# A change to a kernel

A Trainium2 kernel in raw Bass. Each change is traced through the code before it is run; then its result is given, and at the end why.

## The inputs

From the reference program:

~~~python
kernel_name = 'mk_sandwich_d1_jaxref_r2_2a031b'
~~~

The reference program's inputs, by name, type and shape:

~~~text
L0_attn_x: float32 [4, 2048, 512]
L0_attn_Wq: float32 [512, 512]
L0_attn_bq: float32 [512]
L0_attn_Wk: float32 [512, 512]
L0_attn_bk: float32 [512]
L0_attn_Wv: float32 [512, 512]
L0_attn_bv: float32 [512]
L0_attn_Wo: float32 [512, 512]
L0_attn_bo: float32 [512]
L0_ffn_weight: float32 [512, 512]
L0_ffn_bias: float32 [512]
L0_ffn_so_conv_w: float32 [128, 4]
L0_ffn_so_conv_b: float32 [128]
L0_ffn_so_gamma: float32 [128]
L0_ffn_so_beta: float32 [128]
L0_ffn_so_lin_w: float32 [512, 128]
L0_ffn_so_lin_b: float32 [512]
L0_ffn_si_conv_w: float32 [128, 4]
L0_ffn_si_conv_b: float32 [128]
L0_ffn_si_gamma: float32 [128]
L0_ffn_si_beta: float32 [128]
L0_ffn_si_lin_w: float32 [512, 128]
L0_ffn_si_lin_b: float32 [512]
~~~

## The kernel

This version passes the check below. Parts that the changes do not touch are left out, as marked.

~~~python
from contextlib import ExitStack
import numpy as np
import concourse.bass as bass
from concourse import mybir
F32 = mybir.dt.float32
F16 = mybir.dt.float16
ALU = mybir.AluOpType
ACT = mybir.ActivationFunctionType
AX = mybir.AxisListType
P = 128
B, S, D = 4, 2048, 512
G = D // 4
C = D // P
TILES = S // P
GROUP = 4
GROUPS = TILES // GROUP
TOPK = 32
EPS = 1e-5
NEG = 10000.0
W_SCALE = 2.0 ** 8
A_SCALE = 2.0 ** 5
P_SCALE = 2.0 ** 13
QKV_DOWN = A_SCALE / (W_SCALE * W_SCALE)
S_SCALE = 1.0 / (A_SCALE * A_SCALE * float(np.sqrt(np.float32(D))))
Y_DOWN = 1.0 / P_SCALE
O_DOWN = 1.0 / (A_SCALE * W_SCALE)
L_DOWN = 1.0 / (A_SCALE * W_SCALE)
FF_SCALE = W_SCALE * W_SCALE
SIDE = 8
def chunks_of(t):
    return t // GROUP + 1
CHUNKS = sum(chunks_of(t) for t in range(TILES))
def chunk_index(t, j):
    return sum(chunks_of(u) for u in range(t)) + j
class Signal:
    def __init__(self, sem, per_round, late=0, step=1):
        self.sem, self.per, self.late, self.step = sem, per_round, late, step
    def prime(self, eng):
        eng.sem_inc(self.sem, (self.per - self.late) * self.step)
    def at(self, r, i):
        return r * (self.per * self.step) + (self.per + i + 1) * self.step
def layer_block(nc, x, wqkvo, bqk, bv, bo, ffw, ffb, linw, linb, convw, chan, ident, negid, mask, out):
    ctx = ExitStack()
    with ctx:
        def sem(name):
            return ctx.enter_context(nc.semaphore(name))
        def sig(name, per, late=0, step=1):
            return Signal(sem(name), per, late, step)
        x1_d = nc.dram_tensor("x1_scratch", [(B + 1) * TILES + GROUP, P, D], F32, kind="Internal").ap()
        h2_d = nc.dram_tensor("h2_scratch", [(B + 1) * TILES, P, D], F32, kind="Internal").ap()
        xc_d = nc.dram_tensor("xc_scratch", [(B + 1) * TILES, P, 2 * P], F32, kind="Internal").ap()
        x_t = x.rearrange("b (t p) d -> (b t) p d", p=P)
        out_t = out.rearrange("b (t p) d -> (b t) p d", p=P)
        psum = ctx.enter_context(nc.psum_tensor("psum", [P, 8, 512], F32))
        T_BANK = [psum[:, n, :] for n in (0, 1)]
        M_BANK = [psum[:, n, :] for n in (2, 3, 4, 5)]
        Y_BANK = [psum[:, n, :] for n in (6, 7)]
        def keep(name, shape, dt):
            return ctx.enter_context(nc.sbuf_tensor(name, shape, dt))
        idn = keep("idn", [P, P], F32)
# ... lines 61 to 63 left out
        with ExitStack() as actx:
            def sa(name, shape, dt):
                return actx.enter_context(nc.sbuf_tensor(name, shape, dt))
# ... lines 67 to 101 left out
            ve2 = sa("ve2", [P, 1], F32)
            rs2 = sa("rs2", [P, 2, 2], F32)
            st3 = sa("st3", [P, 6], F32)
            mv3 = sa("mv3", [P, 2, 2], F32)
            ve3 = sa("ve3", [P, 1], F32)
            rs3 = sa("rs3", [P, 2, 1], F32)
        with ExitStack() as bctx:
            def sc(name, shape, dt):
                return bctx.enter_context(nc.sbuf_tensor(name, shape, dt))
            fw = sc("fw", [P, 2, C, D], F16)
            lw = sc("lw", [P, 2, 2, D], F16)
            lb = sc("lb", [2, 2, D], F16)
            lb_raw = sc("lb_raw", [1, 2, D], F32)
            lb_half = sc("lb_half", [1, 2, 2, D], F16)
            ones = sc("ones", [2, P], F16)
            ffb_b = sc("ffb_b", [P, D], F32)
            nid = sc("nid", [P, P], F16)
            wstage = sc("wstage", [P, C, D], F32)
            lstage = sc("lstage", [P, 2, D], F32)
            bn_mv = sc("bn_mv", [P, 2, 2], F32)
            bn_ve = sc("bn_ve", [P, 2], F32)
            bn_sc = sc("bn_sc", [P, 2], F32)
            bn_bi = sc("bn_bi", [P, 2], F32)
            xcg = sc("xcg", [P, 2, GROUP, 2, P], F32)
            xa = sc("xa", [P, GROUP, 2, P], F32)
            xaT = sc("xaT", [P, 2, 2, GROUP, 2, P], F16)
            h2 = sc("h2", [P, 4, D], F32)
            x1 = sc("x1", [P, 4, D], F32)
            h2T = sc("h2T", [P, 2, 2, C, P], F16)
            xsT = sc("xsT", [P, 2, 2, C, P], F16)
# ... lines 132 to 186 left out
        def transposes_of(i):
            return [s for s in attention_steps(i) if s[0] in ("hT", "pT", "yT")]
# ... lines 189 to 192 left out
        T_ITEMS = len(t_items)
        assert T_ITEMS % 2 == 0 and len(m_items) % 4 == 0
        t_tail = t_items[t_place["hT", 0]:]
        def t_at(signal, b, step, back=0):
            early = step[0] == "hT" and step[1] < GROUP
            return signal.at(b, t_place[step] - back - (T_ITEMS if early else 0))
# ... lines 199 to 256 left out
        def t_bank(step):
            return T_BANK[t_place[step] % 2]
        def m_bank(step):
            return M_BANK[m_place[step] % 4]
# ... lines 261 to 272 left out
        def wait_apart(eng, signal, value):
            eng.wait_ge(signal.sem, value)
            eng.sem_inc(passed, 1)
        with nc.Block() as block:
            @block.sync
            def _(sp):
                for s in signals_of["sp"]:
                    s.prime(sp)
                sp.dma_start(idn[:], ident).then_inc(const_in, 16)
                for dst, src in ((bqk_s[:], bqk), (bv_b[:], bv)):
                    sp.dma_start(dst, src).then_inc(bias_in, 16)
                w_stage = v[:].rearrange("p h t n -> p (h t n)").bitcast(F32).rearrange("p (w c n) -> p w c n", w=4, c=C)
                def load_x(b, g):
# ... lines 286 to 300 left out
                def row(d, b, t):
                    return d[bass.ds(b * TILES + (TILES + t), 1)].rearrange("o p n -> (o p) n")
                def store_x1(b, t):
                    sp.wait_ge(x1_ok.sem, x1_ok.at(b, t))
                    sp.dma_start(row(x1_d, b, t), xr[:, t % 4, :]).then_inc(x1_out[t % 4].sem, 16)
                def store_h2(b, t):
                    sp.wait_ge(h2_ok.sem, h2_ok.at(b, t))
                    sp.dma_start(row(h2_d, b, t), hb[:, t % 2, :]).then_inc(h2_out[t % 2].sem, 16)
                def store_xc(b, t):
                    sp.wait_ge(x_ev.sem, x_ev.at(b, t))
                    sp.dma_start(row(xc_d, b, t), xcT[:, t % 2].rearrange("p r n -> p (r n)")) \
                        .then_inc(xc_out[t % 2].sem, 16)
                def late_stores(b, g):
                    if g == 0:
                        store_x1(b, -1)
                    if g < 3:
                        store_h2(b, g - 3)
# ... lines 318 to 321 left out
                for dst, src in ((chan_s[:], chan), (bo_b[:], bo), (cw_b[:], convw), (mask_s[:], mask)):
                    sp.dma_start(dst, src).then_inc(const_in, 16)
                sp.wait_ge(setup_pool, 2)
                sp.dma_start(h2_d[TILES - GROUP], hb[:, 0, :]).then_inc(row_out, 16)
# ... lines 326 to 358 left out
                def three(outp, n, total, stat, mov):
                    for k, (a, c) in enumerate(((0, 0), (0, 1), (1, 0))):
                        mm = nc.tensor.matmul(outp, stat(a), mov(c), start=(n == 0 and k == 0),
                                              stop=(n == total - 1 and k == 2))
                    return mm
                def take_t(b, step):
                    pe.wait_ge(t_lo.sem, t_at(t_lo, b, step, 2))
                    return t_bank(step)
# ... lines 367 to 378 left out
                def conv_transposes(b, t, bank):
                    pe.wait_ge(xc_ok.sem, xc_ok.at(b, 2 * t + 1))
                    for r in range(2):
                        mm = nc.tensor.transpose(bank[:, P * r:P * (r + 1)], xcs[:, t % 2, P * r:P * (r + 1)], idn[:])
                    mm.then_inc(x_ps.sem, 1)
# ... lines 384 to 473 left out
            def _(act):
# ... lines 475 to 477 left out
                def weight_hi(w):
                    act.wait_ge(w_in[w], 16)
                    nc.scalar.activation(w_hi[:, w], w_stage[:, w], ACT.Copy, scale=W_SCALE).then_inc(setup_act, 1)
                def hi_half(b, step, dst, scale):
                    act.wait_ge(t_ps.sem, t_at(t_ps, b, step))
                    src = t_bank(step)[:, 0:dst.shape[-1]] if len(dst.shape) == 2 else t_bank(step).rearrange("p (c n) -> p c n", c=C)
                    nc.scalar.activation(dst, src, ACT.Copy, scale=scale).then_inc(t_hi.sem, 1)
                def hi_h(b, t):
                    j = t % GROUP
                    hi_half(b, ("hT", t), hT[(t // GROUP) % 2][:, 0, :, P * j:P * (j + 1)], W_SCALE)
                def relu_kq(b, g, kind, c):
# ... lines 489 to 496 left out
                    nc.scalar.activation(dst[:, 0, c, 512 * g:512 * (g + 1)], m_bank(step), ACT.Relu, bias=bias,
                                         scale=QKV_DOWN).then_inc(kq_ev.sem, 1)
                def hi_v(b, t):
                    act.wait_ge(v_ev.sem, v_ev.at(b, t))
                    nc.scalar.activation(v[:, 0, t, :], raw[:, t % 2, :], ACT.Relu).then_inc(v_hi.sem, 1)
                def relu_o(b, t):
                    act.wait_ge(o_ev.sem, o_ev.at(b, t))
                    nc.scalar.activation(ob[:, t % 2, :], ob[:, t % 2, :], ACT.Relu).then_inc(relu_ok.sem, 1)
                def normed(b, t):
                    act.wait_ge(rs2_ok.sem, rs2_ok.at(b, t))
                    nc.scalar.activation(ob[:, t % 2, :], ob[:, t % 2, :], ACT.Identity, bias=rs2[:, t % 2, 1:2],
                                         scale=rs2[:, t % 2, 0:1]).then_inc(n_ok.sem, 1)
                def conv_out(b, t):
                    act.wait_ge(x_ps.sem, x_ps.at(b, t))
# ... lines 511 to 577 left out
            def _(dve):
# ... lines 579 to 581 left out
                def weight_lo(n, w):
                    dve.wait_ge(setup_act, n + 1)
                    nc.vector.scalar_tensor_tensor(w_lo[:, w], w_stage[:, w], W_SCALE, w_hi[:, w], ALU.mult, ALU.subtract) \
                        .then_inc(setup_dve, 1)
                def lo_half(b, step, dst, hi, scale):
                    dve.wait_ge(t_hi.sem, t_at(t_hi, b, step))
                    src = t_bank(step)[:, 0:dst.shape[-1]] if len(dst.shape) == 2 else t_bank(step).rearrange("p (c n) -> p c n", c=C)
                    nc.vector.scalar_tensor_tensor(dst, src, scale, hi, ALU.mult, ALU.subtract).then_inc(t_lo.sem, 1)
                def lo_h(b, t):
                    j, h = t % GROUP, hT[(t // GROUP) % 2]
                    lo_half(b, ("hT", t), h[:, 1, :, P * j:P * (j + 1)], h[:, 0, :, P * j:P * (j + 1)], W_SCALE)
                def ln_stats(b, g, j):
                    dve.wait_ge(xg_in[j].sem, xg_in[j].at(b, g))
                    nc.vector.bn_stats(st1[:, j, :], xg[:, j, :]).then_inc(ln_stat.sem, 1)
                    wait_apart(dve, ln_stat, ln_stat.at(b, GROUP * g + j))
                    nc.vector.bn_aggr(mv1[:, g % 2, j, :], st1[:, j, :]).then_inc(ln_mv.sem, 1)
                def ln_norm(b, g):
                    dve.wait_ge(ln_rs.sem, ln_rs.at(b, g))
                    for j in range(GROUP):
                        nc.vector.tensor_scalar(xg[:, j, :], xg[:, j, :], mv1[:, g % 2, j, 0:1], rs1[:, g % 2, j:j + 1],
                                                ALU.subtract, ALU.mult).then_inc(hn_ok.sem, 1)
                def lo_kq(b, g, kind, c):
                    n = 8 * g + 4 * kind + c
                    dst = (kT, qT)[kind][:, :, c, 512 * g:512 * (g + 1)]
                    dve.wait_ge(kq_ev.sem, kq_ev.at(b, n))
                    nc.vector.tensor_tensor(dst[:, 1], raw[:, n % 2, :], dst[:, 0], ALU.subtract).then_inc(kq_lo.sem, 1)
                def bias_v(b, g, j):
                    t = GROUP * g + j
# ... lines 610 to 616 left out
                def lo_v(b, t):
                    dve.wait_ge(v_hi.sem, v_hi.at(b, t))
                    nc.vector.scalar_tensor_tensor(v[:, 1, t, :], raw[:, t % 2, :], 0.0, v[:, 0, t, :], ALU.max, ALU.subtract) \
                        .then_inc(v_lo.sem, 1)
                def bias_o(b, t):
                    dve.wait_ge(o_ps.sem, o_ps.at(b, t))
                    dve.wait_ge(x1_ok.sem, x1_ok.at(b, t - 2))
                    nc.vector.scalar_tensor_tensor(ob[:, t % 2, :], m_bank(("o", t)), O_DOWN, bo_b[:], ALU.mult, ALU.add) \
                        .then_inc(o_ev.sem, 1)
                def attention_stats(b, t):
                    dve.wait_ge(relu_ok.sem, relu_ok.at(b, t))
                    nc.vector.bn_stats(st2[:], ob[:, t % 2, :]).then_inc(st2_ok.sem, 1)
                    wait_apart(dve, st2_ok, st2_ok.at(b, t))
                    nc.vector.bn_aggr(mv2[:, t % 2, :], st2[:]).then_inc(mv2_ok.sem, 1)
# ... lines 631 to 635 left out
                def second_norm(b, t):
# ... lines 637 to 639 left out
                    nc.vector.tensor_scalar(hb[:, t % 2, :], xr[:, t % 4, :], mv3[:, t % 2, 0:1], rs3[:, t % 2, 0:1],
                                            ALU.subtract, ALU.mult).then_inc(h2_ok.sem, 1)
                def convolution(b, t, r):
                    dve.wait_ge(h2_ok.sem, h2_ok.at(b, t))
                    dve.wait_ge(xc_ok.sem, xc_ok.at(b, 2 * t + r - 1))
                    nc.vector.tensor_tensor(prod[:], hb[:, t % 2, :], cw_b[:, r, :], ALU.mult).then_inc(pr_ok.sem, 1)
                    dve.wait_ge(pr_ok.sem, pr_ok.at(b, 2 * t + r))
                    dve.wait_ge(x_ps.sem, x_ps.at(b, t - 2))
# ... lines 648 to 767 left out
            def _(pool):
                for s in signals_of["pool"]:
                    s.prime(pool)
                nc.gpsimd.memset(expo[:], -0.5).then_inc(setup_pool, 1)
                def ln_scale(b, g):
                    wait_apart(pool, ln_mv, ln_mv.at(b, GROUP * g + GROUP - 1))
                    nc.gpsimd.tensor_scalar(ve1[:], mv1[:, g % 2, :, 1], EPS, None, ALU.add).then_inc(ln_ve.sem, 1)
                    pool.wait_ge(ln_ve.sem, ln_ve.at(b, g))
                    nc.gpsimd.tensor_tensor(rs1[:, g % 2, :], ve1[:], expo[:, 0:GROUP], ALU.pow).then_inc(ln_rs.sem, 1)
                def attention_scale(b, t):
                    m = mv2[:, t % 2, :]
                    wait_apart(pool, mv2_ok, mv2_ok.at(b, t))
                    nc.gpsimd.tensor_scalar(ve2[:], m[:, 1:2], EPS, None, ALU.add).then_inc(ve2_ok.sem, 1)
                    pool.wait_ge(ve2_ok.sem, ve2_ok.at(b, t))
                    nc.gpsimd.tensor_tensor(rs2[:, t % 2, 0:1], ve2[:], expo[:, 0:1], ALU.pow).then_inc(rsd2_ok.sem, 1)
                    wait_apart(pool, rsd2_ok, rsd2_ok.at(b, t))
                    nc.gpsimd.tensor_scalar(rs2[:, t % 2, 1:2], m[:, 0:1], rs2[:, t % 2, 0:1], -1.0, ALU.mult, ALU.mult) \
                        .then_inc(rs2_ok.sem, 1)
                def residual(b, t):
                    pool.wait_ge(n_ok.sem, n_ok.at(b, t))
                    pool.wait_ge(xr_in[t % 4].sem, xr_in[t % 4].at(b, t // 4))
                    nc.gpsimd.tensor_tensor(xr[:, t % 4, :], ob[:, t % 2, :], xr[:, t % 4, :], ALU.add).then_inc(x1_ok.sem, 1)
                def second_scale(b, t):
                    wait_apart(pool, mv3_ok, mv3_ok.at(b, t))
                    nc.gpsimd.tensor_scalar(ve3[:], mv3[:, t % 2, 1:2], EPS, None, ALU.add).then_inc(ve3_ok.sem, 1)
                    pool.wait_ge(ve3_ok.sem, ve3_ok.at(b, t))
                    nc.gpsimd.tensor_tensor(rs3[:, t % 2, :], ve3[:], expo[:, 0:1], ALU.pow).then_inc(rs3_ok.sem, 1)
                def late_tiles(b, g):
                    if g < 2:
                        second_scale(b, g - 2)
                    if g == 0:
                        attention_scale(b, -1)
                        residual(b, -1)
                pool.wait_ge(setup_pool, 1)
                ln_scale(0, 0)
                for a in (yT, ob, xr, hb, xcs, xcT, mv2, mv3, rs2, rs3):
                    nc.gpsimd.memset(a[:], 0.0)
                nc.gpsimd.memset(bn_all[:], 0.0).then_inc(setup_pool, 1)
                pool.wait_ge(setup_pool, 2)
                with pool.Fori(0, B) as b:
                    for g in range(GROUPS):
                        if g + 1 < GROUPS:
                            ln_scale(b, g + 1)
                        late_tiles(b, g)
                    for i in range(TILES + 3):
                        if 0 <= i - 4 < TILES:
                            attention_scale(b, i - 4)
                        if i == TILES:
                            ln_scale(b + 1, 0)
                        if 0 <= i - 5 < TILES:
                            second_scale(b, i - 5)
                        if 0 <= i - 4 < TILES:
                            residual(b, i - 4)
                for g in range(GROUPS):
                    late_tiles(B, g)
        R = B * TILES // SIDE
        def sig_b(name, per, late=0, step=1):
            return Signal(sem("b_" + name), per, late, step)
        LAG_IN, LAG_Z, LAG_STAT, LAG_NORM, LAG_OUT = 2, 3, 4, 5, 6
        TOP_STEPS = 2 * (2 * (TOPK // 8) - 1)
        setup_b = {e: sem("setup_b_" + e) for e in ("in", "act", "dve", "pool", "lb")}
        xc_in = [sig_b(f"xc_in{n}", 1, step=16) for n in range(2)]
        h2_in = [sig_b(f"h2_in{n}", SIDE // 4, step=16) for n in range(4)]
        x1_in = [sig_b(f"x1_in{n}", SIDE // 4, late=int(n >= 2), step=16) for n in range(4)]
        out_st = [sig_b(f"out_st{n}", SIDE // 2, late=LAG_OUT // 2, step=16) for n in range(2)]
        gelu_ok = sig_b("gelu_ok", 2)
        xa_hi = sig_b("xa_hi", 2)
        xa_lo = sig_b("xa_lo", 2)
        lg_ps = sig_b("lg_ps", 2 * SIDE)
        mx_ok = sig_b("mx_ok", 2 * SIDE)
        nmx_ok = sig_b("nmx_ok", 2 * SIDE)
        e8_ok = sig_b("e8_ok", 2 * SIDE)
        ex_ok = sig_b("ex_ok", 2 * SIDE)
# ... lines 841 to 875 left out
        L_BANK = [psum[:, n, :] for n in (0, 1)]
        HT_BANK, XT_BANK = psum[:, 2, :], psum[:, 3, :]
        F_BANK = [psum[:, n, :] for n in (4, 5)]
        I_BANK = [psum[:, n, :] for n in (6, 7)]
        OUT, IN = 0, 1
        def tile_row(r, n):
            return r * -SIDE + (B * TILES - GROUP - GROUP * (n // GROUP) + n % GROUP)
        with nc.Block() as block:
            @block.sync
            def _(sp):
                for s in signals_b["sp"]:
                    s.prime(sp)
                sp.dma_start(wstage[:], ffw.rearrange("(c p) n -> p c n", p=P)).then_inc(setup_b["in"], 16)
                sp.dma_start(lstage[:], linw).then_inc(setup_b["in"], 16)
                sp.dma_start(lb_raw[:], linb).then_inc(setup_b["in"], 16)
                sp.dma_start(ffb_b[:], ffb).then_inc(setup_b["in"], 16)
                sp.dma_start(nid[:], negid).then_inc(setup_b["in"], 16)
                def load_conv(r, side):
                    if side < 2:
                        sp.wait_ge(gelu_ok.sem, gelu_ok.at(r, side - 2))
                    else:
                        sp.wait_ge(gelu_ok.sem, gelu_ok.at(r, 0))
                    rows = xc_d[bass.ds(tile_row(r, GROUP * side) + TILES, GROUP)].rearrange("t p n -> p t n")
                    sp.dma_start(xcg[:, side % 2].rearrange("p t r n -> p t (r n)"), rows).then_inc(xc_in[side % 2].sem, 16)
                def load_h2(r, n):
                    sp.wait_ge(xs_ok.sem, xs_ok.at(r, n - 4))
                    sp.wait_ge(hT_ps.sem, hT_ps.at(r, n - 4))
                    sp.dma_start(h2[:, n % 4, :], h2_d[bass.ds(tile_row(r, n) + TILES, 1)].rearrange("o p n -> (o p) n")) \
                        .then_inc(h2_in[n % 4].sem, 16)
                def load_x1(r, n):
                    sp.wait_ge(out_ok.sem, out_ok.at(r, n - 4))
                    sp.dma_start(x1[:, n % 4, :], x1_d[bass.ds(tile_row(r, n) + TILES, 1)].rearrange("o p n -> (o p) n")) \
                        .then_inc(x1_in[n % 4].sem, 16)
                def store(r, n):
                    sp.wait_ge(out_ok.sem, out_ok.at(r, n))
                    sp.dma_start(out[bass.ds(tile_row(r, n), 1)].rearrange("o p n -> (o p) n"), zn[:, n % 2, :]) \
                        .then_inc(out_st[n % 2].sem, 16)
                load_conv(0, 0)
                sp.wait_ge(setup_b["pool"], 1)
                sp.wait_ge(setup_b["dve"], 1)
                sp.wait_ge(setup_b["act"], 3)
                sp.wait_ge(setup_b["dve"], 4)
                for a in range(2):
                    sp.dma_start(lb[a:a + 1], lb_half[:, a]).then_inc(setup_b["lb"], 16)
                load_h2(0, 0)
                with sp.Fori(0, R) as r:
                    for n in range(SIDE):
                        if n == 0:
                            load_conv(r, 1)
                        if n == GROUP:
                            load_conv(r, 2)
                        load_h2(r, n + 1)
                        load_x1(r, n - 2)
                        store(r, n - LAG_OUT)
                for n in range(LAG_OUT):
                    if n < 2:
                        load_x1(R, n - 2)
                    store(R, n - LAG_OUT)
                sp.wait_ge(h2_in[0].sem, h2_in[0].at(R, 0))
                for s in out_st:
                    sp.wait_ge(s.sem, s.at(R, -1))
            @block.tensor
            def _(pe):
                for s in signals_b["pe"]:
                    s.prime(pe)
                pe.wait_ge(setup_b["in"], 16 * 5)
                pe.wait_ge(setup_b["dve"], 4)
                pe.wait_ge(setup_b["pool"], 1)
                pe.wait_ge(setup_b["lb"], 32)
                def three(outp, n, total, stat, mov, fresh=True):
                    for k, (a, c) in enumerate(((0, 0), (0, 1), (1, 0))):
                        mm = nc.tensor.matmul(outp, stat(a), mov(c), start=(fresh and n == 0 and k == 0),
                                              stop=(n == total - 1 and k == 2))
                    return mm
                def logits(r, n):
                    group, j = (n // GROUP) % 2, n % GROUP
                    pe.wait_ge(xa_lo.sem, xa_lo.at(r, n // GROUP))
                    for s in range(2):
                        pe.wait_ge(ex_ok.sem, ex_ok.at(r, 2 * n - 2 + s))
                        nc.tensor.matmul(L_BANK[s], ones[:], lb[:, s, :], start=True, stop=False)
                        three(L_BANK[s], 0, 1, lambda a: xaT[:, group, a, j, s, :], lambda a: lw[:, s, a, :],
                              fresh=False).then_inc(lg_ps.sem, 1)
                def transposed(src, bank, signal):
                    for c in range(C):
                        mm = nc.tensor.matmul(bank[:, P * c:P * (c + 1)], src[:, P * c:P * (c + 1)], idn[:],
                                              is_transpose=True, start=(c == 0), stop=(c == C - 1), skip_group_check=True)
                    mm.then_inc(signal.sem, 1)
                def less_hi(bank, hi, signal):
                    nc.tensor.matmul(bank, nid[:], hi.rearrange("p c n -> p (c n)"), start=False, stop=True,
                                     skip_group_check=True).then_inc(signal.sem, 1)
                def product(bank, pair, signal):
                    for c in range(C):
                        mm = three(bank, c, C, lambda a: pair[:, a, c, :], lambda a: fw[:, a, c, :])
                    mm.then_inc(signal.sem, 1)
                def step(r, n, tail=False):
                    def due(lag):
                        return not tail or n - lag < 0
                    if not tail:
                        logits(r, n + 1)
                        pe.wait_ge(h2_in[n % 4].sem, h2_in[n % 4].at(r, n // 4))
                        pe.wait_ge(hT_lo.sem, hT_lo.at(r, n - 1))
                        transposed(h2[:, n % 4, :], HT_BANK, hT_ps)
                    m = n - 1
                    if due(1):
                        pe.wait_ge(hT_lo.sem, hT_lo.at(r, m))
                        pe.wait_ge(tf_ok.sem, tf_ok.at(r, m - 2))
                        product(F_BANK[m % 2], h2T[:, m % 2], full_ps)
                    if not tail:
                        pe.wait_ge(hT_hi.sem, hT_hi.at(r, n))
                        less_hi(HT_BANK, h2T[:, n % 2, 0], hm_ps)
                    if due(1):
                        pe.wait_ge(xs_ok.sem, xs_ok.at(r, m))
                        pe.wait_ge(xT_lo.sem, xT_lo.at(r, m - 1))
                        transposed(xs[:, m % 2, :], XT_BANK, xT_ps)
                    if due(LAG_IN):
                        k = n - LAG_IN
                        pe.wait_ge(xT_lo.sem, xT_lo.at(r, k))
                        pe.wait_ge(tin_ok.sem, tin_ok.at(r, k - 2))
                        product(I_BANK[k % 2], xsT[:, k % 2], in_ps)
                    if due(1):
                        pe.wait_ge(xT_hi.sem, xT_hi.at(r, m))
                        less_hi(XT_BANK, xsT[:, m % 2, 0], xm_ps)
                logits(0, 0)
                with pe.Fori(0, R) as r:
                    for n in range(SIDE):
                        step(r, n)
                for n in range(LAG_OUT):
                    step(R, n, tail=True)
            @block.scalar
            def _(act):
                for s in signals_b["act"]:
                    s.prime(act)
                act.wait_ge(setup_b["in"], 16 * 5)
                nc.scalar.activation(fw[:, 0], wstage[:], ACT.Copy, scale=W_SCALE).then_inc(setup_b["act"], 1)
                nc.scalar.activation(lw[:, :, 0, :], lstage[:], ACT.Copy, scale=W_SCALE).then_inc(setup_b["act"], 1)
                nc.scalar.activation(lb_half[:, 0], lb_raw[:], ACT.Copy, scale=W_SCALE).then_inc(setup_b["act"], 1)
                act.wait_ge(setup_b["pool"], 6)
                act.wait_ge(setup_b["dve"], 4)
                def gelu(r, side):
                    slot = side % 2
                    act.wait_ge(xc_in[slot].sem, xc_in[slot].at(r, side // 2))
                    act.wait_ge(xa_lo.sem, xa_lo.at(r, side - 1))
                    for s in range(2):
                        i = nc.scalar.activation(xa[:, :, s, :], xcg[:, slot, :, s, :], ACT.Gelu, bias=bn_bi[:, s:s + 1],
                                                 scale=bn_sc[:, s:s + 1])
                    i.then_inc(gelu_ok.sem, 1)
                    act.wait_ge(gelu_ok.sem, gelu_ok.at(r, side))
                    act.wait_ge(lg_ps.sem, lg_ps.at(r, 2 * (GROUP * (side - 1)) - 1))
                    nc.scalar.activation(xaT[:, slot, 0].rearrange("p t s n -> p (t s n)"),
                                         xa[:].rearrange("p t s n -> p (t s n)"), ACT.Copy, scale=A_SCALE).then_inc(xa_hi.sem, 1)
                def exponentials(r, n):
                    for s in range(2):
                        i = 2 * n + s
                        act.wait_ge(mx_ok.sem, mx_ok.at(r, i))
                        nc.scalar.activation(nmx[:, s:s + 1], m8[:, s, 0:1], ACT.Copy, scale=-L_DOWN).then_inc(nmx_ok.sem, 1)
                    for s in range(2):
                        i = 2 * n + s
                        act.wait_ge(nmx_ok.sem, nmx_ok.at(r, i))
                        nc.scalar.activation(e8[:, s, :], m8[:, s, :], ACT.Exp, bias=nmx[:, s:s + 1], scale=L_DOWN) \
                            .then_inc(e8_ok.sem, 1)
                        act.wait_ge(sel_ok.sem, sel_ok.at(r, i - 8))
                        nc.scalar.activation(ex[:, n % 4, s, :], L_BANK[s], ACT.Exp, bias=nmx[:, s:s + 1], scale=L_DOWN,
                                             accum_out=den[:, n % 2, s:s + 1]).then_inc(ex_ok.sem, 1)
                def half(r, k, before, bank, dst, after):
                    act.wait_ge(before.sem, before.at(r, k))
                    nc.scalar.activation(dst, bank.rearrange("p (c n) -> p c n", c=C), ACT.Copy, scale=W_SCALE) \
                        .then_inc(after.sem, 1)
                def step(r, n, tail=False):
                    def due(lag):
                        return not tail or n - lag < 0
                    if not tail:
                        half(r, n, hT_ps, HT_BANK, h2T[:, n % 2, 0], hT_hi)
                    if due(1):
                        k = n - 1
                        act.wait_ge(full_ps.sem, full_ps.at(r, k))
                        act.wait_ge(rden_ok.sem, rden_ok.at(r, k))
                        act.wait_ge(zn_ok.sem, zn_ok.at(r, k - 8))
                        nc.scalar.activation(zz[:, k % 8, :], F_BANK[k % 2], ACT.Copy, scale=rden[:, k % 4, OUT:OUT + 1]) \
                            .then_inc(tf_ok.sem, 1)
                    if not tail:
                        half(r, n, hm_ps, HT_BANK, h2T[:, n % 2, 1], hT_lo)
                    if due(1):
                        half(r, n - 1, xT_ps, XT_BANK, xsT[:, (n - 1) % 2, 0], xT_hi)
                    if not tail:
                        exponentials(r, n + 1)
                    if due(LAG_IN):
                        k = n - LAG_IN
                        act.wait_ge(in_ps.sem, in_ps.at(r, k))
                        act.wait_ge(z0_ok.sem, z0_ok.at(r, k - 2))
                        nc.scalar.activation(t_in[:, k % 2, :], I_BANK[k % 2], ACT.Copy, scale=rden[:, k % 4, IN:IN + 1]) \
                            .then_inc(tin_ok.sem, 1)
                    if due(1):
                        half(r, n - 1, xm_ps, XT_BANK, xsT[:, (n - 1) % 2, 1], xT_lo)
                    if due(LAG_STAT):
                        k = n - LAG_STAT
                        z = zz[:, k % 8, :]
                        act.wait_ge(z_ok.sem, z_ok.at(r, k))
                        act.wait_ge(zsq_ok.sem, zsq_ok.at(r, k - 1))
                        nc.scalar.activation(junk[:], z, ACT.Copy, accum_out=zsum[:, k % 2:k % 2 + 1]).then_inc(zsum_ok.sem, 1)
                        act.wait_ge(zsum_ok.sem, zsum_ok.at(r, k))
                        nc.scalar.activation(zneg[:, k % 4:k % 4 + 1], zsum[:, k % 2:k % 2 + 1], ACT.Copy, scale=-1.0 / D) \
                            .then_inc(zneg_ok.sem, 1)
                        act.wait_ge(zneg_ok.sem, zneg_ok.at(r, k))
                        nc.scalar.activation(junk[:], z, ACT.Square, bias=zneg[:, k % 4:k % 4 + 1],
                                             accum_out=zsq[:, k % 2:k % 2 + 1]).then_inc(zsq_ok.sem, 1)
                    if due(LAG_NORM):
                        k = n - LAG_NORM
                        act.wait_ge(zsc_ok.sem, zsc_ok.at(r, k))
                        act.wait_ge(out_st[k % 2].sem, out_st[k % 2].at(r, k // 2 - 1))
                        nc.scalar.activation(zn[:, k % 2, :], zz[:, k % 8, :], ACT.Identity, bias=zsc[:, k % 2, 1:2],
                                             scale=zsc[:, k % 2, 0:1]).then_inc(zn_ok.sem, 1)
                    if not tail and n == 1:
                        gelu(r, 1)
                    if not tail and n == GROUP + 1:
                        gelu(r, 2)
                gelu(0, 0)
                exponentials(0, 0)
                with act.Fori(0, R) as r:
                    for n in range(SIDE):
                        step(r, n)
                for n in range(LAG_OUT):
                    step(R, n, tail=True)
            @block.vector
            def _(dve):
                for s in signals_b["dve"]:
                    s.prime(dve)
                for a in (ex, rest, h2T, xsT, zn):
                    nc.vector.memset(a[:], 0.0)
                nc.vector.memset(ones[:], A_SCALE)
                for s in range(2):
                    i = nc.vector.bn_aggr(bn_mv[:, s, :], bn_all[:, TILES:, s, :])
                i.then_inc(setup_b["dve"], 1)
                dve.wait_ge(setup_b["in"], 16 * 5)
                nc.vector.tensor_scalar(ffb_b[:], ffb_b[:], FF_SCALE, None, ALU.mult)
                for n, (dst, src, hi) in enumerate(((fw[:, 1], wstage[:], fw[:, 0]), (lw[:, :, 1, :], lstage[:], lw[:, :, 0, :]),
                                                    (lb_half[:, 1], lb_raw[:], lb_half[:, 0]))):
                    dve.wait_ge(setup_b["act"], n + 1)
                    nc.vector.scalar_tensor_tensor(dst, src, W_SCALE, hi, ALU.mult, ALU.subtract).then_inc(setup_b["dve"], 1)
                dve.wait_ge(setup_b["pool"], 1)
                def gelu_lo(r, side):
                    dve.wait_ge(xa_hi.sem, xa_hi.at(r, side))
                    hi, lo = (xaT[:, side % 2, a].rearrange("p t s n -> p (t s n)") for a in range(2))
                    nc.vector.scalar_tensor_tensor(lo, xa[:].rearrange("p t s n -> p (t s n)"), A_SCALE, hi, ALU.mult,
                                                   ALU.subtract).then_inc(xa_lo.sem, 1)
                def largest(r, n):
                    for s in range(2):
                        wait_apart(dve, lg_ps, lg_ps.at(r, 2 * n + s))
                        nc.vector.max(m8[:, s, :], L_BANK[s]).then_inc(mx_ok.sem, 1)
                def step(r, n):
                    first = TOP_STEPS * n
                    def remove(k, s, dst, eight, src):
                        if k == 0:
                            dve.wait_ge(ex_ok.sem, ex_ok.at(r, 2 * n + s))
                        if k == 6:
                            dve.wait_ge(sel_ok.sem, sel_ok.at(r, 2 * (n - 2) + 1))
                        wait_apart(dve, top_ok, top_ok.at(r, first + 2 * k + s - 2))
                        nc.vector.match_replace(dst, eight, src, 0.0).then_inc(top_ok.sem, 1)
                    def next_eight(k, s, dst, src):
                        wait_apart(dve, top_ok, top_ok.at(r, first + 2 * k + s - 2))
                        nc.vector.max(dst, src).then_inc(top_ok.sem, 1)
                    for s in range(2):
                        remove(0, s, cut[:, s, 0, :], e8[:, s, :], ex[:, n % 4, s, :])
                    for s in range(2):
                        next_eight(1, s, c8[:, s, 0, :], cut[:, s, 0, :])
                    for s in range(2):
                        remove(2, s, cut[:, s, 1, :], c8[:, s, 0, :], cut[:, s, 0, :])
                    dve.wait_ge(ex_ok.sem, ex_ok.at(r, 2 * n + 1))
                    nc.vector.reciprocal(rden[:, n % 4, :], den[:, n % 2, :]).then_inc(rden_ok.sem, 1)
                    largest(r, n + 1)
                    for s in range(2):
                        next_eight(3, s, c8[:, s, 1, :], cut[:, s, 1, :])
                    for s in range(2):
                        remove(4, s, cut[:, s, 0, :], c8[:, s, 1, :], cut[:, s, 1, :])
                    if n == 2:
                        gelu_lo(r, 1)
                    if n == GROUP + 2:
                        gelu_lo(r, 2)
                    for s in range(2):
                        next_eight(5, s, c8[:, s, 2, :], cut[:, s, 0, :])
                    for s in range(2):
                        remove(6, s, rest[:, n % 2, s, :], c8[:, s, 2, :], cut[:, s, 0, :])
                gelu_lo(0, 0)
                largest(0, 0)
                with dve.Fori(0, R) as r:
                    for n in range(SIDE):
                        step(r, n)
            @block.gpsimd
            def _(pool):
                for s in signals_b["pool"]:
                    s.prime(pool)
                for a in (h2, x1, zz, t_in, rden, zneg, zsc):
                    nc.gpsimd.memset(a[:], 0.0)
                nc.gpsimd.memset(zsq[:], 0.0).then_inc(setup_b["pool"], 1)
                pool.wait_ge(setup_b["dve"], 1)
                for n, op in enumerate((
                        lambda: nc.gpsimd.tensor_scalar(bn_ve[:], bn_mv[:, :, 1], EPS, None, ALU.add),
                        lambda: nc.gpsimd.tensor_tensor(bn_ve[:], bn_ve[:], expo[:, 0:2], ALU.pow),
                        lambda: nc.gpsimd.tensor_tensor(bn_sc[:], bn_ve[:], chan_s[:, :, 1], ALU.mult),
                        lambda: nc.gpsimd.tensor_tensor(bn_bi[:], bn_mv[:, :, 0], bn_sc[:], ALU.mult),
                        lambda: nc.gpsimd.tensor_tensor(bn_bi[:], chan_s[:, :, 2], bn_bi[:], ALU.subtract))):
                    pool.wait_ge(setup_b["pool"], n + 1)
                    op().then_inc(setup_b["pool"], 1)
                pool.wait_ge(setup_b["dve"], 2)
                def step(r, n, tail=False):
                    def due(lag):
                        return not tail or n - lag < 0
                    if due(1):
                        k = n - 1
                        top = TOP_STEPS * (k + 1) - 1
                        slot = k % 2
                        pool.wait_ge(top_ok.sem, top_ok.at(r, top))
                        pool.wait_ge(xs_ok.sem, xs_ok.at(r, k - 2))
                        nc.gpsimd.tensor_tensor(sel[:, slot, IN, :], ex[:, k % 4, IN, :], rest[:, slot, IN, :], ALU.subtract) \
                            .then_inc(sel_ok.sem, 1)
                        pool.wait_ge(sel_ok.sem, sel_ok.at(r, 2 * k))
                        pool.wait_ge(xT_ps.sem, xT_ps.at(r, k - 2))
                        pool.wait_ge(h2_in[k % 4].sem, h2_in[k % 4].at(r, k // 4))
                        nc.gpsimd.tensor_tensor(xs[:, slot, :], sel[:, slot, IN, :], h2[:, k % 4, :], ALU.mult).then_inc(xs_ok.sem, 1)
                        pool.wait_ge(t1_ok.sem, t1_ok.at(r, k - 2))
                        nc.gpsimd.tensor_tensor(sel[:, slot, OUT, :], ex[:, k % 4, OUT, :], rest[:, slot, OUT, :], ALU.subtract) \
                            .then_inc(sel_ok.sem, 1)
                        pool.wait_ge(sel_ok.sem, sel_ok.at(r, 2 * k + 1))
                        pool.wait_ge(tf_ok.sem, tf_ok.at(r, k))
                        nc.gpsimd.tensor_tensor(zz[:, k % 8, :], zz[:, k % 8, :], sel[:, slot, OUT, :], ALU.mult).then_inc(t1_ok.sem, 1)
                    if due(LAG_Z):
                        k = n - LAG_Z
                        z = zz[:, k % 8, :]
                        pool.wait_ge(tin_ok.sem, tin_ok.at(r, k))
                        pool.wait_ge(t1_ok.sem, t1_ok.at(r, k))
                        nc.gpsimd.tensor_tensor(z, z, t_in[:, k % 2, :], ALU.add).then_inc(z0_ok.sem, 1)
                        pool.wait_ge(z0_ok.sem, z0_ok.at(r, k))
                        nc.gpsimd.tensor_tensor(z, z, ffb_b[:], ALU.add).then_inc(z_ok.sem, 1)
                    if due(LAG_NORM):
                        k = n - LAG_NORM
                        wait_apart(pool, zsq_ok, zsq_ok.at(r, k))
                        nc.gpsimd.tensor_scalar(zvar[:], zsq[:, k % 2:k % 2 + 1], 1.0 / D, EPS * FF_SCALE * FF_SCALE, ALU.mult,
                                                ALU.add).then_inc(zvar_ok.sem, 1)
                        pool.wait_ge(zvar_ok.sem, zvar_ok.at(r, k))
                        nc.gpsimd.tensor_tensor(zsc[:, k % 2, 0:1], zvar[:], expo[:, 0:1], ALU.pow).then_inc(zrs_ok.sem, 1)
                        pool.wait_ge(zrs_ok.sem, zrs_ok.at(r, k))
                        nc.gpsimd.tensor_tensor(zsc[:, k % 2, 1:2], zneg[:, k % 4:k % 4 + 1], zsc[:, k % 2, 0:1], ALU.mult) \
                            .then_inc(zsc_ok.sem, 1)
                    if due(LAG_OUT):
                        k = n - LAG_OUT
                        pool.wait_ge(zn_ok.sem, zn_ok.at(r, k))
                        pool.wait_ge(x1_in[k % 4].sem, x1_in[k % 4].at(r, k // 4))
                        nc.gpsimd.tensor_tensor(zn[:, k % 2, :], zn[:, k % 2, :], x1[:, k % 4, :], ALU.add).then_inc(out_ok.sem, 1)
                with pool.Fori(0, R) as r:
                    for n in range(SIDE):
# ... lines 1225 to 1227 left out
OUT_ROWS = B * TILES + 8
def kernel(**inputs):
    import concourse.bacc as bacc
    from concourse.bass_utils import run_bass_kernel_spmd
    def a(name):
        return np.asarray(inputs["L0_" + name])
    def rows(v):
        return np.ascontiguousarray(np.broadcast_to(v.reshape(1, -1), (P, v.size)))
    def columns(v):
        return v.reshape(-1, P).T
    ident = np.eye(P, dtype=np.float32)
    negid = (-np.eye(P) / W_SCALE).astype(np.float16)
    mask = np.zeros((P, 512), np.float32)
    mask[:, 384:] = np.where(np.arange(P)[None, :] > np.arange(P)[:, None], -NEG / S_SCALE, 0.0)
    arrays = {
        "x": a("attn_x"),
        "wqkvo": np.stack([a("attn_W" + w) for w in "qkvo"]),
        "bqk": np.ascontiguousarray(np.stack([columns(a("attn_b" + w)) for w in "qk"], 1)),
        "bv": rows(a("attn_bv")), "bo": rows(a("attn_bo")),
        "ffw": a("ffn_weight"), "ffb": rows(a("ffn_bias")),
        "linw": np.ascontiguousarray(np.stack([a("ffn_so_lin_w").T, a("ffn_si_lin_w").T], 1)),
        "linb": np.stack([a("ffn_so_lin_b"), a("ffn_si_lin_b")])[None],
        "convw": np.ascontiguousarray(np.stack([rows(a("ffn_so_conv_w").ravel()), rows(a("ffn_si_conv_w").ravel())], 1)),
        "chan": np.ascontiguousarray(np.stack([np.stack([a(f"ffn_{s}_{n}") for n in ("conv_b", "gamma", "beta")], 1)
                                               for s in ("so", "si")], 1)),
        "ident": ident, "negid": negid, "mask": mask,
    }
    nc = bacc.Bacc("TRN2", target_bir_lowering=False, num_devices=1)
    aps = [nc.dram_tensor(n, v.shape, mybir.dt.from_np(v.dtype), kind="ExternalInput").ap() for n, v in arrays.items()]
    out = nc.dram_tensor("out", [OUT_ROWS, P, D], F32, kind="ExternalOutput").ap()
    layer_block(nc, *aps, out)
    r = run_bass_kernel_spmd(nc, [arrays], core_ids=[0])
    return np.asarray(r.results[0]["out"])[:B * TILES].reshape(B, S, D)
~~~

## The check

Each version is built for the chip and then run in the instruction-level simulator with its race detector on. The run must end, and the outputs must be finite and agree with the reference within bounds. A version can fail by a data race, a semaphore race, a deadlock, NaN or inf, wrong values, a read of memory that it has not written, or a refusal by the build. The simulator fills memory that was never written with NaN and refuses most reads of bytes that still belong to an earlier tile.

## Change 1, to the kernel above

~~~diff
--- before.py
+++ after.py
@@ -111,8 +111,8 @@
             fw = sc("fw", [P, 2, C, D], F16)
             lw = sc("lw", [P, 2, 2, D], F16)
             lb = sc("lb", [2, 2, D], F16)
-            lb_raw = sc("lb_raw", [1, 2, D], F32)
-            lb_half = sc("lb_half", [1, 2, 2, D], F16)
+            lb_raw = sc("lb_raw", [2, 2, D], F32)
+            lb_hi = sc("lb_hi", [2, 2, D], F16)
             ones = sc("ones", [2, P], F16)
             ffb_b = sc("ffb_b", [P, D], F32)
             nid = sc("nid", [P, P], F16)
@@ -825,7 +825,7 @@
             return Signal(sem("b_" + name), per, late, step)
         LAG_IN, LAG_Z, LAG_STAT, LAG_NORM, LAG_OUT = 2, 3, 4, 5, 6
         TOP_STEPS = 2 * (2 * (TOPK // 8) - 1)
-        setup_b = {e: sem("setup_b_" + e) for e in ("in", "act", "dve", "pool", "lb")}
+        setup_b = {e: sem("setup_b_" + e) for e in ("lin", "ffw", "act", "dve", "pool")}
         xc_in = [sig_b(f"xc_in{n}", 1, step=16) for n in range(2)]
         h2_in = [sig_b(f"h2_in{n}", SIDE // 4, step=16) for n in range(4)]
         x1_in = [sig_b(f"x1_in{n}", SIDE // 4, late=int(n >= 2), step=16) for n in range(4)]
@@ -885,11 +885,6 @@
             def _(sp):
                 for s in signals_b["sp"]:
                     s.prime(sp)
-                sp.dma_start(wstage[:], ffw.rearrange("(c p) n -> p c n", p=P)).then_inc(setup_b["in"], 16)
-                sp.dma_start(lstage[:], linw).then_inc(setup_b["in"], 16)
-                sp.dma_start(lb_raw[:], linb).then_inc(setup_b["in"], 16)
-                sp.dma_start(ffb_b[:], ffb).then_inc(setup_b["in"], 16)
-                sp.dma_start(nid[:], negid).then_inc(setup_b["in"], 16)
                 def load_conv(r, side):
                     if side < 2:
                         sp.wait_ge(gelu_ok.sem, gelu_ok.at(r, side - 2))
@@ -911,13 +906,12 @@
                     sp.dma_start(out[bass.ds(tile_row(r, n), 1)].rearrange("o p n -> (o p) n"), zn[:, n % 2, :]) \
                         .then_inc(out_st[n % 2].sem, 16)
                 load_conv(0, 0)
-                sp.wait_ge(setup_b["pool"], 1)
-                sp.wait_ge(setup_b["dve"], 1)
-                sp.wait_ge(setup_b["act"], 3)
-                sp.wait_ge(setup_b["dve"], 4)
-                for a in range(2):
-                    sp.dma_start(lb[a:a + 1], lb_half[:, a]).then_inc(setup_b["lb"], 16)
+                for dst, src in ((lstage[:], linw), (lb_raw[:], linb), (nid[:], negid)):
+                    sp.dma_start(dst, src).then_inc(setup_b["lin"], 16)
+                sp.dma_start(wstage[:], ffw.rearrange("(c p) n -> p c n", p=P)).then_inc(setup_b["ffw"], 16)
+                sp.dma_start(ffb_b[:], ffb).then_inc(setup_b["ffw"], 16)
                 load_h2(0, 0)
+                sp.wait_ge(setup_b["pool"], 6)
                 with sp.Fori(0, R) as r:
                     for n in range(SIDE):
                         if n == 0:
@@ -938,10 +932,8 @@
             def _(pe):
                 for s in signals_b["pe"]:
                     s.prime(pe)
-                pe.wait_ge(setup_b["in"], 16 * 5)
-                pe.wait_ge(setup_b["dve"], 4)
-                pe.wait_ge(setup_b["pool"], 1)
-                pe.wait_ge(setup_b["lb"], 32)
+                pe.wait_ge(setup_b["lin"], 16 * 3)
+                pe.wait_ge(setup_b["dve"], 3)
                 def three(outp, n, total, stat, mov, fresh=True):
                     for k, (a, c) in enumerate(((0, 0), (0, 1), (1, 0))):
                         mm = nc.tensor.matmul(outp, stat(a), mov(c), start=(fresh and n == 0 and k == 0),
@@ -996,6 +988,8 @@
                         pe.wait_ge(xT_hi.sem, xT_hi.at(r, m))
                         less_hi(XT_BANK, xsT[:, m % 2, 0], xm_ps)
                 logits(0, 0)
+                pe.wait_ge(setup_b["dve"], 5)
+                pe.wait_ge(setup_b["pool"], 6)
                 with pe.Fori(0, R) as r:
                     for n in range(SIDE):
                         step(r, n)
@@ -1005,12 +999,6 @@
             def _(act):
                 for s in signals_b["act"]:
                     s.prime(act)
-                act.wait_ge(setup_b["in"], 16 * 5)
-                nc.scalar.activation(fw[:, 0], wstage[:], ACT.Copy, scale=W_SCALE).then_inc(setup_b["act"], 1)
-                nc.scalar.activation(lw[:, :, 0, :], lstage[:], ACT.Copy, scale=W_SCALE).then_inc(setup_b["act"], 1)
-                nc.scalar.activation(lb_half[:, 0], lb_raw[:], ACT.Copy, scale=W_SCALE).then_inc(setup_b["act"], 1)
-                act.wait_ge(setup_b["pool"], 6)
-                act.wait_ge(setup_b["dve"], 4)
                 def gelu(r, side):
                     slot = side % 2
                     act.wait_ge(xc_in[slot].sem, xc_in[slot].at(r, side // 2))
@@ -1088,8 +1076,18 @@
                         gelu(r, 1)
                     if not tail and n == GROUP + 1:
                         gelu(r, 2)
+                act.wait_ge(setup_b["lin"], 16 * 3)
+                nc.scalar.activation(lw[:, :, 0, :], lstage[:], ACT.Copy, scale=W_SCALE).then_inc(setup_b["act"], 1)
+                nc.scalar.activation(lb_raw[:], lb_raw[:], ACT.Copy, scale=W_SCALE).then_inc(setup_b["act"], 1)
+                act.wait_ge(setup_b["act"], 2)
+                nc.scalar.activation(lb_hi[:], lb_raw[:], ACT.Copy).then_inc(setup_b["act"], 1)
+                act.wait_ge(setup_b["pool"], 5)
                 gelu(0, 0)
+                act.wait_ge(setup_b["ffw"], 16 * 2)
+                nc.scalar.activation(fw[:, 0], wstage[:], ACT.Copy, scale=W_SCALE).then_inc(setup_b["act"], 1)
                 exponentials(0, 0)
+                act.wait_ge(setup_b["pool"], 6)
+                act.wait_ge(setup_b["dve"], 5)
                 with act.Fori(0, R) as r:
                     for n in range(SIDE):
                         step(r, n)
@@ -1099,19 +1097,18 @@
             def _(dve):
                 for s in signals_b["dve"]:
                     s.prime(dve)
-                for a in (ex, rest, h2T, xsT, zn):
-                    nc.vector.memset(a[:], 0.0)
-                nc.vector.memset(ones[:], A_SCALE)
                 for s in range(2):
                     i = nc.vector.bn_aggr(bn_mv[:, s, :], bn_all[:, TILES:, s, :])
                 i.then_inc(setup_b["dve"], 1)
-                dve.wait_ge(setup_b["in"], 16 * 5)
-                nc.vector.tensor_scalar(ffb_b[:], ffb_b[:], FF_SCALE, None, ALU.mult)
-                for n, (dst, src, hi) in enumerate(((fw[:, 1], wstage[:], fw[:, 0]), (lw[:, :, 1, :], lstage[:], lw[:, :, 0, :]),
-                                                    (lb_half[:, 1], lb_raw[:], lb_half[:, 0]))):
-                    dve.wait_ge(setup_b["act"], n + 1)
-                    nc.vector.scalar_tensor_tensor(dst, src, W_SCALE, hi, ALU.mult, ALU.subtract).then_inc(setup_b["dve"], 1)
-                dve.wait_ge(setup_b["pool"], 1)
+                for a in (ex[:, 3], rest[:, 1], h2T[:, 1], xsT[:, 0]):
+                    nc.vector.memset(a, 0.0)
+                nc.vector.memset(ones[:], -A_SCALE)
+                dve.wait_ge(setup_b["act"], 1)
+                nc.vector.scalar_tensor_tensor(lw[:, :, 1, :], lstage[:], W_SCALE, lw[:, :, 0, :], ALU.mult, ALU.subtract) \
+                    .then_inc(setup_b["dve"], 1)
+                dve.wait_ge(setup_b["act"], 3)
+                nc.vector.scalar_tensor_tensor(lb[:], lb_hi[:], idn[0:2, 1:2], lb_raw[:], ALU.mult, ALU.subtract) \
+                    .then_inc(setup_b["dve"], 1)
                 def gelu_lo(r, side):
                     dve.wait_ge(xa_hi.sem, xa_hi.at(r, side))
                     hi, lo = (xaT[:, side % 2, a].rearrange("p t s n -> p (t s n)") for a in range(2))
@@ -1155,7 +1152,13 @@
                     for s in range(2):
                         remove(6, s, rest[:, n % 2, s, :], c8[:, s, 2, :], cut[:, s, 0, :])
                 gelu_lo(0, 0)
+                dve.wait_ge(setup_b["ffw"], 16 * 2)
+                nc.vector.tensor_scalar(ffb_b[:], ffb_b[:], FF_SCALE, None, ALU.mult).then_inc(setup_b["dve"], 1)
                 largest(0, 0)
+                dve.wait_ge(setup_b["act"], 4)
+                nc.vector.scalar_tensor_tensor(fw[:, 1], wstage[:], W_SCALE, fw[:, 0], ALU.mult, ALU.subtract) \
+                    .then_inc(setup_b["dve"], 1)
+                dve.wait_ge(setup_b["pool"], 6)
                 with dve.Fori(0, R) as r:
                     for n in range(SIDE):
                         step(r, n)
@@ -1163,9 +1166,6 @@
             def _(pool):
                 for s in signals_b["pool"]:
                     s.prime(pool)
-                for a in (h2, x1, zz, t_in, rden, zneg, zsc):
-                    nc.gpsimd.memset(a[:], 0.0)
-                nc.gpsimd.memset(zsq[:], 0.0).then_inc(setup_b["pool"], 1)
                 pool.wait_ge(setup_b["dve"], 1)
                 for n, op in enumerate((
                         lambda: nc.gpsimd.tensor_scalar(bn_ve[:], bn_mv[:, :, 1], EPS, None, ALU.add),
@@ -1173,9 +1173,13 @@
                         lambda: nc.gpsimd.tensor_tensor(bn_sc[:], bn_ve[:], chan_s[:, :, 1], ALU.mult),
                         lambda: nc.gpsimd.tensor_tensor(bn_bi[:], bn_mv[:, :, 0], bn_sc[:], ALU.mult),
                         lambda: nc.gpsimd.tensor_tensor(bn_bi[:], chan_s[:, :, 2], bn_bi[:], ALU.subtract))):
-                    pool.wait_ge(setup_b["pool"], n + 1)
+                    if n:
+                        pool.wait_ge(setup_b["pool"], n)
                     op().then_inc(setup_b["pool"], 1)
-                pool.wait_ge(setup_b["dve"], 2)
+                for a in (h2[:, 3], x1[:], zz[:, 2:7], t_in[:, 1], rden[:], zneg[:], zsc[:]):
+                    nc.gpsimd.memset(a, 0.0)
+                nc.gpsimd.memset(zsq[:], 0.0).then_inc(setup_b["pool"], 1)
+                pool.wait_ge(setup_b["dve"], 4)
                 def step(r, n, tail=False):
                     def due(lag):
                         return not tail or n - lag < 0
@@ -1246,7 +1250,7 @@
         "bv": rows(a("attn_bv")), "bo": rows(a("attn_bo")),
         "ffw": a("ffn_weight"), "ffb": rows(a("ffn_bias")),
         "linw": np.ascontiguousarray(np.stack([a("ffn_so_lin_w").T, a("ffn_si_lin_w").T], 1)),
-        "linb": np.stack([a("ffn_so_lin_b"), a("ffn_si_lin_b")])[None],
+        "linb": np.stack([np.stack([a("ffn_so_lin_b"), a("ffn_si_lin_b")])] * 2),
         "convw": np.ascontiguousarray(np.stack([rows(a("ffn_so_conv_w").ravel()), rows(a("ffn_si_conv_w").ravel())], 1)),
         "chan": np.ascontiguousarray(np.stack([np.stack([a(f"ffn_{s}_{n}") for n in ("conv_b", "gamma", "beta")], 1)
                                                for s in ("so", "si")], 1)),
~~~

### Trace

1. The hunks in order.
- Allocation: `lb_raw` becomes [2,2,D] F32; `lb_half` is replaced by `lb_hi` [2,2,D] F16.
- Semaphores: `setup_b` keys "in" and "lb" become "lin" and "ffw".
- SP: five setup DMAs move behind `load_conv(0, 0)` (three on "lin", two on "ffw"). Four waits and the `lb` DMAs go. A wait pool>=6 comes after `load_h2(0, 0)`.
- PE: entry waits become lin>=48 and dve>=3; dve>=5 and pool>=6 come after `logits(0, 0)`.
- ACT: setup is reordered around `gelu(0, 0)`; `lb_raw` is scaled in place.
- DVE: memsets narrow to `ex[:, 3]`, `rest[:, 1]`, `h2T[:, 1]`, `xsT[:, 0]`; `zn` is dropped; `ones` becomes -A_SCALE; `lb` is computed directly.
- Pool: the batch-norm chain goes first; memsets narrow to `h2[:, 3]`, `zz[:, 2:7]`, `t_in[:, 1]`; the final wait is dve>=4.
- Host: `linb` is doubled to [2,2,D].

2. New counts. act: lw hi 1, lb_raw 2, lb_hi 3, fw hi 4. dve: bn_aggr 1, lw lo 2, lb 3, ffb_b 4, fw lo 5. pool: chain 1 to 5, `zsq` memset 6. Is there a cycle? dve 1 frees the pool chain. Pool 5 frees `gelu(0, 0)`, then `gelu_lo(0, 0)`, then `logits(0, 0)`, then `largest(0, 0)`. act 4 is issued before `exponentials(0, 0)` and needs only ffw>=32, so dve 5 follows. Pool 6 comes before the pool's wait dve>=4. Every wait can be met. Each DMA wait names the full total, 48 or 32.

3. The bias. Column `idn[0:2, 1:2]` is [0, 1]. Partition 0 gives `lb` = -raw, rounded to F16, which is -hi. Partition 1 gives hi - raw = -lo. With `ones` = -A_SCALE the matmul adds A_SCALE·(hi+lo), as before. All operands are in SBUF and start at partition 0, and the scalar is F32. `dve.wait_ge(setup_b["act"], 3)` orders both reads. The `ones` memset precedes the dve 2 and 3 increments, and PE waits dve>=3. PE first reads `fw` in `product`, after dve>=5.

4. Signal arithmetic. `at(0, i)` = (per+i+1)·step and priming gives (per-late)·step. A wait at r=0 is therefore free when i <= -1-late. For `h2_in`, per=2, late=0, step=16: primed to 32.

5. Narrowed memsets, first trips at r=0.
- Lag 1, k=-1: `h2T[:, 1]`, `ex[:, 3]`, `rest[:, 1]`, `h2[:, 3]`, `rden[:, 3]` are all zeroed. `zz[:, 7]` is written by ACT's Copy from `F_BANK[1]` before the pool's `tf_ok` wait.
- Lag 2: k=-2 reads `xsT[:, 0]`, zeroed. k=-1 reads `xsT[:, 1]`, written from XT_BANK in step 0.
- Lag 3: k=-3 reads `zz[:, 5]` and `t_in[:, 1]`, zeroed. k=-2 reads `t_in[:, 0]`, written by ACT in step 0.
- Lag 4 and 5: k=-5 and -4 read `zz` slots 3 and 4, inside 2:7.

All of these are covered.

6. `zn` has lost its memset. Who reads it first? Pool step n=0 with `LAG_OUT` = 6 has k=-6 and runs `tensor_tensor(zn[:, 0, :], zn[:, 0, :], x1[:, 2, :], ALU.add)` after `zn_ok.at(0, -6)`. ACT writes `zn[:, k % 2, :]` with k = n-5, and its loop makes 8 increments a round, starting at k=-5. Its writes are: step 0 slot 1 (k=-5), step 1 slot 0 (k=-4). No printed line produces k=-6. The declaration of `zn_ok` is left out. With 8 increments a round and the first one standing for k=-5, the value `at(0, -5)` = per-4 must be primed+1, so primed = per-5 = `at(0, -6)`. The wait at k=-6 is thus met by priming alone.

ACT's step-1 write waits `out_st[0].at(0, -3)` = (4-3+1)·16 = 32. The priming is (4-3)·16 = 16, so the write needs the first store of slot 0. That store is `store(0, -6)`, which waits `out_ok.at(0, -6)`, and that comes from the pool's add. The pool's read of `zn[:, 0]` therefore comes before any block-B write of it, on every schedule that gets that far. The allocation of `zn` and the pool's loop body (lines 1225 to 1227) are left out. `zn` is absent from block A's memset list `(yT, ob, xr, hb, xcs, xcT, mv2, mv3, rs2, rs3)`. The removed memset was its only printed writer before that read. This is a read of unwritten memory.

7. Pool order inside step 0: lag 1, lag 3, lag 5, then lag 6. The `zn` read is the last instruction of the pool's first step. It needs PE's `product` and ACT's `tf_ok` from step 0, so all setup runs first, and a fault in setup would be met earlier.

8. `load_h2(0, 0)` lost the waits pool>=1, dve>=1, act>=3 and dve>=4. It writes `h2[:, 0]`, while the pool memsets only `h2[:, 3]`, which is disjoint. Slot 3 is loaded in the loop, after `sp.wait_ge(setup_b["pool"], 6)`. The `x1` loads `load_x1(0, -2)` are also behind that line. `store(0, -6)` writes row 60-0... precisely `tile_row(0, -6)` = 64-4+8+2 = 70, below OUT_ROWS = 72, so it is in bounds.

9. Same-engine neighbours. The Trainium skill, "VectorE: DVE Perf Modes", warns that consecutive DVE operations without a semaphore do not make a read-after-write safe.
- ACT: the in-place `lb_raw` is followed by `act.wait_ge(setup_b["act"], 2)`, which closes it.
- DVE: `rest[:, 1]` is rewritten only in step 1, many semaphore waits later. `ex[:, 3]`, `h2T[:, 1]` and `xsT[:, 0]` are read by Pool after dve>=4 and by PE after dve>=5.
- Pool: the old `pool.wait_ge(setup_b["pool"], 1)` followed the memsets. Now the memsets are followed only by the wait dve>=4, and the pool never waits for its own 6. Step 0 reads `h2[:, 3]` after `xT_ps.at(0, -3)` and `h2_in[3].at(0, -1)`, the latter free. Does anything order the memset before this read? Step 0 opens with `top_ok.at(0, -1)`, free if primed, then a `sel` operation and `pool.wait_ge(sel_ok.sem, sel_ok.at(r, 2 * k))`. That wait is on a later Pool instruction over the same partitions. The Trainium skill, "GPSIMD Engine Reference", says each core serves its own 16 partitions and takes the next instruction after its share of the last. The wait on the later instruction stands between the memset and the read. The `zz` and `zsq` reads follow `tf_ok`, which ACT gives after pool>=6.

10. ACT's `gelu(0, 0)` reads `bn_sc` and `bn_bi` after pool>=5. `exponentials(0, 0)` writes `ex[:, 0]`, `nmx`, `e8` and `den[:, 0]`, none of which is memset any more. The pool reads `ffb_b` after dve>=4. `fw` lo reads `wstage` after ffw>=32 and act>=4. The SBUF growth is nil: `lb_raw` keeps 4096 bytes per partition, and `lb_hi` takes 2048 against 4096 for `lb_half`.

11. Weighing. The setup ordering, the counts and the bias arithmetic close. The one possible earlier fault is the pool's memsets without a self-wait, and step 9 found a wait in between. The certain fault is step 6: the pool's first-step add reads `zn[:, 0, :]` before any write under that name. The result would go only to discarded row 70, but the simulator refuses bytes of an earlier tile, and SBUF was used by block A's tensors. The forecast is a refused read of unwritten or stale memory at `nc.gpsimd.tensor_tensor(zn[:, k % 2, :], ...)` for r=0, n=0.

Verdict before the run: it reads memory that it has not written, or goes out of bounds (chance of passing: 9 in 100).

### Result

The version read memory that it had not written, or went out of bounds.

~~~text
RuntimeError: Attempt to read data for sbuf tensor zn (id: 73) accessed memory that's potentially conflicting with
  - work (line 66, 
~~~

## Trying a fix

Step 6 found this fault: the message names `zn`, whose slot 0 the pool's first `LAG_OUT` add reads unwritten. The other tensor is `work`; the message is cut after "line 66". A repair must zero `zn[:, 0]` in the DVE list, which the pool's wait dve>=4 already orders.

~~~diff
--- before.py
+++ after.py
@@ -1101,5 +1101,5 @@
                     i = nc.vector.bn_aggr(bn_mv[:, s, :], bn_all[:, TILES:, s, :])
                 i.then_inc(setup_b["dve"], 1)
-                for a in (ex[:, 3], rest[:, 1], h2T[:, 1], xsT[:, 0]):
+                for a in (ex[:, 3], rest[:, 1], h2T[:, 1], xsT[:, 0], zn[:, 0]):
                     nc.vector.memset(a, 0.0)
                 nc.vector.memset(ones[:], -A_SCALE)
~~~

The memset precedes DVE increments 2, 3 and 4, and the pool waits for 4 before its first add. ACT's first write of slot 0 waits for the first store of that slot, hence for the add. Slot 1 is written by ACT with k=-5 before the pool reads it. No count or space total changes. The remaining risk is a second fault in a later step or in left-out lines; the other first reads of narrowed tensors appear covered. Chance of passing: 88 in 100.

The patched version passed the check.

The run confirms that zeroing `zn[:, 0]` before the pool's first add suffices in the simulator; the patched version was not run on a chip. The patch cures the fault and gives up one slot's narrowing. "A repair must zero `zn[:, 0]` in the DVE list" is too strong: the pool's list before the `zsq` memset is another place. That the pool's loop starts with k=-6 rests on left-out lines 1225 to 1227.

## Why change 1 failed

The rule comes from the check: most reads of bytes that were not written under the tensor's own name, or that still belong to an earlier tile, are refused. Before the change, `for a in (ex, rest, h2T, xsT, zn)` zeroed both slots on DVE, ahead of the increment behind `pool.wait_ge(setup_b["dve"], 2)`. By the code, only the checker objects: the stale sum goes to a row cut off by `[:B * TILES]`, and ACT then overwrites the slot from `zz` (chip not run).

The trace in hindsight. The forecast was right, and step 6 decided it. Step 6 inferred the priming of `zn_ok` from increment counts, its declaration being left out, and assumed that the pool's left-out loop body calls `step(r, n)`; the message on `zn` agrees with both. Step 9's doubt, pool memsets without a wait on the pool's own count 6, is settled for the simulator: the patched version keeps that order and passes. That says nothing about the chip.

To carry over. When the initial memsets of a lagged software pipeline are narrowed, list for every lag the negative-index slots read in the first round, including the longest lag and in-place updates whose result is discarded. Give each such slot a write under its own name, ordered before the read: the check refuses most reads without one.
